# A change to a kernel

A Trainium2 kernel in raw Bass. Each change is traced through the code before it is run; then its result is given, and at the end why.

## The inputs

The reference program's inputs, by name, type and shape:

~~~text
r_dense_x: float32 [512, 128]
ids: int32 [512, 26]
tbl_0: float32 [1250, 128]
tbl_1: float32 [12500, 128]
tbl_2: float32 [1250, 128]
tbl_3: float32 [1000, 128]
tbl_4: float32 [1250, 128]
tbl_5: float32 [1250, 128]
tbl_6: float32 [125000, 128]
tbl_7: float32 [12500, 128]
tbl_8: float32 [1250, 128]
tbl_9: float32 [1000, 128]
tbl_10: float32 [1000, 128]
tbl_11: float32 [1250, 128]
tbl_12: float32 [1000, 128]
tbl_13: float32 [12500, 128]
tbl_14: float32 [12500, 128]
tbl_15: float32 [12500, 128]
tbl_16: float32 [12500, 128]
tbl_17: float32 [1250, 128]
tbl_18: float32 [12500, 128]
tbl_19: float32 [12500, 128]
tbl_20: float32 [1250, 128]
tbl_21: float32 [1250, 128]
tbl_22: float32 [1000, 128]
tbl_23: float32 [1250, 128]
tbl_24: float32 [1250, 128]
tbl_25: float32 [1000, 128]
W_top1: float32 [479, 512]
b_top1: float32 [512]
W_top2: float32 [512, 256]
b_top2: float32 [256]
W_top3: float32 [256, 1]
~~~

## The kernel

This version passes the check below. Lines that stand in the diff are not repeated here, as marked.

~~~python
from contextlib import ExitStack
import concourse.bass as bass
from concourse import mybir
F32 = mybir.dt.float32
F32R = mybir.dt.float32r
I32 = mybir.dt.int32
ALU = mybir.AluOpType
ACT = mybir.ActivationFunctionType
P = 128
TILES = 4
BATCH = TILES * P
FIELDS = 26
SLOTS = FIELDS + 1
# ... lines 14 to 48 stand in the diff
    (26, 24, [(0, 1, 2)]),
    (4, 0, [(8, 8, 3), (1, 0, 4), (0, 1, 4)]),
    (8, 0, [(1, 0, 8), (0, 1, 8)]),
    (24, 16, [(1, 0, 3), (0, 1, 8)]),
    (16, 0, [(1, 0, 11), (0, 1, 16)]),
]
def pack_order():
    order = []
    for g0, f0, dims in PACKS:
        box = [(f0, g0)]
        for step_g, step_f, count in dims:
            box = [(f + n * step_f, g + n * step_g) for f, g in box for n in range(count)]
        order += box
    return order
# ... lines 63 to 79 stand in the diff
        def sem(name):
# ... lines 81 to 99 stand in the diff
        w1_sb = sb("w1_sb", [P, PAIR_CHUNKS + 1, H1])
        w2_sb = sb("w2_sb", [P, N1, H2])
        w3_sb = sb("w3_sb", [P, N2])
        b1_sb = sb("b1_sb", [P, N1])
        b2_sb = sb("b2_sb", [P, N2])
        h1 = sb("h1", [P, N1, P])
        h2 = sb("h2", [P, N2, P])
        y = sb("y", [1, BATCH])
        turn_ps = ctx.enter_context(nc.psum_tensor("turn_ps", [P, 2, 512], F32))
# ... lines 109 to 134 stand in the diff
        pairs_turned = sem("pairs_turned")
        pairs_saved = [sem("pairs_saved_dve"), sem("pairs_saved_act")]
        h1_done = sem("h1_done")
        h1_saved = [sem("h1_saved_dve"), sem("h1_saved_act")]
        h2_done = sem("h2_done")
        h2_saved = [sem("h2_saved_dve"), sem("h2_saved_act")]
# ... lines 141 to 384 stand in the diff
                dve.wait_ge(dots_ready, t + 1)
                at = 0
                for g, f, dims in PACKS:
                    n = 1
                    for _, _, count in dims:
                        n *= count
                    src = bass.AP(tensor=dots[:].tensor, offset=g * 32 + f,
                                  ap=[[SLOTS * 32, P]] + [[32 * step_g + step_f, count]
                                                          for step_g, step_f, count in dims])
                    names = "abc"[:len(dims)]
# ... lines 395 to 510 stand in the diff
    from concourse.bass_utils import run_bass_kernel_spmd
    row_of = {}
    for i in range(SLOTS):
        for j in range(i + 1, SLOTS):
            row_of[i, j] = len(row_of)
    order = [row_of[tuple(sorted((SLOT_FIELDS[f], SLOT_FIELDS[g])))] for f, g in pack_order()]
    w1_in = np.asarray(inputs["W_top1"])
    w1 = np.zeros(((PAIR_CHUNKS + 1) * P, H1), w1_in.dtype)
    w1[:PAIRS] = w1_in[np.array(order)]
# ... lines 520 to 528 stand in the diff
        "w2": inputs["W_top2"],
# ... lines 530 to 536 stand in the diff
    for name, a in arrays.items():
        given[f"{name}_dram"] = np.ascontiguousarray(a)
# ... lines 539 to 545 stand in the diff
~~~

## The check

Each version is built for the chip and then run in the instruction-level simulator with its race detector on. The run must end, and the outputs must be finite and agree with the reference within bounds. A version can fail by a data race, a semaphore race, a deadlock, NaN or inf, wrong values, a read of memory that it has not written, or a refusal by the build. The simulator fills memory that was never written with NaN and refuses most reads of bytes that still belong to an earlier tile.

## Change 1, to the kernel above

~~~diff
--- before.py
+++ after.py
@@ -14,35 +14,28 @@
 D = 128
 VOCAB = [1250, 12500, 1250, 1000, 1250, 1250, 125000, 12500, 1250, 1000, 1000, 1250, 1000,
          12500, 12500, 12500, 12500, 1250, 12500, 12500, 1250, 1250, 1000, 1250, 1250, 1000]
-EARLY_FIELDS = [3, 9, 10, 12, 22]
-LATE_FIELDS = [25, 0, 2, 4]
-ONEHOT_FIELDS = EARLY_FIELDS + LATE_FIELDS
-GATHER_FIELDS = [f for f in range(FIELDS) if f not in ONEHOT_FIELDS]
-SLOT_FIELDS = EARLY_FIELDS + [FIELDS] + LATE_FIELDS + GATHER_FIELDS
-NE = len(EARLY_FIELDS)
-NL = len(LATE_FIELDS)
-NO = len(ONEHOT_FIELDS)
+LOOK_FIELDS = [3, 9, 10, 12, 22, 25, 0, 2, 4, 5]
+GATHER_FIELDS = [f for f in range(FIELDS) if f not in LOOK_FIELDS]
+NL = len(LOOK_FIELDS)
 NG = len(GATHER_FIELDS)
-DENSE = NE
-KNOWN = NO + 1
-ROWS = 125
-CHUNKS = [VOCAB[f] // ROWS for f in ONEHOT_FIELDS]
-CHUNK0 = [sum(CHUNKS[:i]) for i in range(NO)]
+DENSE = NL
+SLOT_FIELDS = LOOK_FIELDS + [FIELDS] + GATHER_FIELDS
+CHUNKS = [-(-VOCAB[f] // P) for f in LOOK_FIELDS]
+CHUNK0 = [sum(CHUNKS[:i]) for i in range(NL + 1)]
 MAX_CHUNKS = max(CHUNKS)
-HELD = 4
-MADE = 3
-GROUP_SIZES = [4, 4, 4, 3, 2]
-GROUPS = [range(sum(GROUP_SIZES[:i]), sum(GROUP_SIZES[:i + 1])) for i in range(len(GROUP_SIZES))]
-NGROUPS = len(GROUPS)
-HALF_GROUPS = [range(2), range(2, NGROUPS)]
-HALVES = [slice(0, GROUPS[1].stop), slice(GROUPS[1].stop, NG)]
-JQ = P // 4
-QB = JQ // 2
+CHUNK_KINDS = sorted(set(CHUNKS))
+ACT_CHUNKS = 1
+RING = 16
+HELD = 3
+GROUP = 4
+NGROUPS = NG // GROUP
 H1 = 512
 H2 = 256
 N1 = H1 // P
 N2 = H2 // P
 N1_DVE = N1 - 1
+JQ = P // 4
+QB = JQ // 2
 PACKS = [
     (1, 0, [(2, 2, 13)]),
     (2, 0, [(4, 4, 6), (1, 0, 2), (0, 1, 2)]),
@@ -63,17 +56,9 @@
 PAIRS = SLOTS * (SLOTS - 1) // 2
 assert sorted(pack_order()) == [(f, g) for f in range(SLOTS) for g in range(f + 1, SLOTS)]
 PAIR_CHUNKS = -(-PAIRS // P)
-LATE_AFTER = {"gram": [NE], "pairs": [NE + 1], "layer1": [NE + 2, NE + 3]}
-MAKE_BEFORE = {"dots": [NE, NE + 1], "pairs_t": [NE + 2], "h1": [NE + 3]}
-TURN_AFTER = {1: ["late"], 2: [0, 1], 3: [2], 4: [3, 4]}
-WX_AFTER, W1_AFTER, W2_AFTER = HELD, NE + 1, NE + 3
-RELOAD_AFTER = {NE + 1: 0, NE + 2: 1}
-START_GROUPS = [4]
-KEEP_CLOCK = 4
-NEXT_AFTER = {"gram": [0], "pairs": [1], "layer1": [2, 3]}
-def slot(i):
-    return i if i < NE else i + 1
-def build(nc, ids_gather, ids_late_in, ids_onehot, x, tables, w1, b1, w2, b2, w3, out):
+def turn_index(t, g):
+    return 1 + t * NGROUPS + g
+def build(nc, ids_gather, ids_look, x, tables, looks, w1, b1, w2, b2, w3, out):
     with ExitStack() as ctx:
         def sb(name, shape, dt=F32):
             return ctx.enter_context(nc.sbuf_tensor(name, shape, dt))
@@ -81,19 +66,19 @@
             return ctx.enter_context(nc.semaphore(name))
         ident = sb("ident", [P, P])
         zeros = sb("zeros", [P, P])
-        row_ids = sb("row_ids", [P, 2, MAX_CHUNKS])
-        ids_now = sb("ids_now", [P, NG], I32)
-        ids_late = sb("ids_late", [P, NL], I32)
+        row_ids = sb("row_ids", [P, len(CHUNK_KINDS), MAX_CHUNKS])
+        minus_ids = sb("minus_ids", [P, len(CHUNK_KINDS), MAX_CHUNKS])
+        ids_rows = sb("ids_rows", [P, TILES * NG], I32)
         ids_wide = sb("ids_wide", [P, HELD, BATCH], I32)
         table = sb("table", [P, HELD, MAX_CHUNKS, D])
         high = sb("high", [P, HELD, MAX_CHUNKS, D], F32R)
-        low = sb("low", [P, MADE, MAX_CHUNKS, D], F32R)
-        onehot = sb("onehot", [P, MADE, MAX_CHUNKS, BATCH], F32R)
-        rows = sb("rows", [P, NG, D])
-        rows_late = sb("rows_late", [P, NL, D])
+        low = sb("low", [P, HELD, MAX_CHUNKS, D], F32R)
+        onehot = sb("onehot", [P, RING, BATCH], F32R)
+        apart = sb("apart", [P, BATCH])
+        rows = sb("rows", [P, TILES * NG, D])
         x_rows = sb("x_rows", [P, TILES, D])
-        known = sb("known", [P, KNOWN, BATCH])
-        vecs = sb("vecs", [P, P, SLOTS])
+        dense = sb("dense", [P, BATCH])
+        vecs = sb("vecs", [P, BATCH, SLOTS])
         dots = sb("dots", [P, SLOTS, 32])
         pairs = sb("pairs", [P, PAIR_CHUNKS * P])
         pairs_t = sb("pairs_t", [P, PAIR_CHUNKS, P])
@@ -109,26 +94,25 @@
         look_ps = ctx.enter_context(nc.psum_tensor("look_ps", [P, 2, 512], F32))
         gram_ps = ctx.enter_context(nc.psum_tensor("gram_ps", [P, 2, 512], F32))
         mlp_ps = ctx.enter_context(nc.psum_tensor("mlp_ps", [P, 2, 512], F32))
-        ids_landed = [sem("ids_landed_a"), sem("ids_landed_b")]
-        ids_late_landed = sem("ids_late_landed")
-        wide_landed = [sem(f"wide_landed{i}") for i in range(NO)]
-        x_landed = sem("x_landed")
-        table_landed = [sem(f"table_landed{i}") for i in range(NO)]
-        wx_landed, w1_landed, w2_landed, small_landed = sem("wx_landed"), sem("w1_landed"), sem("w2_landed"), sem("small_landed")
-        rows_landed = [sem(f"rows_landed{g}") for g in range(NGROUPS)]
-        rows_late_landed = sem("rows_late_landed")
-        group_begun = sem("group_begun")
+        ids_landed = sem("ids_landed")
+        wide_landed = [sem(f"wide_landed{i}") for i in range(NL)]
+        table_landed = [sem(f"table_landed{i}") for i in range(NL)]
+        x_landed, w1_landed, w2_landed, small_landed = sem("x_landed"), sem("w1_landed"), sem("w2_landed"), sem("small_landed")
+        rows_landed = [[sem(f"rows_landed{t}_{g}") for g in range(NGROUPS)] for t in range(TILES)]
         blank = sem("blank")
         consts_ready = sem("consts_ready")
         zeros_ready = sem("zeros_ready")
+        minus_ready = sem("minus_ready")
         high_ready = sem("high_ready")
         low_ready = sem("low_ready")
-        onehot_ready = sem("onehot_ready")
+        hot_dve = sem("hot_dve")
+        hot_act = sem("hot_act")
+        apart_ready = sem("apart_ready")
+        chunk_used = sem("chunk_used")
+        look_saved = sem("look_saved")
         turned = sem("turned")
         turn_saved = sem("turn_saved")
-        looked = sem("looked")
-        look_saved = sem("look_saved")
-        known_placed = sem("known_placed")
+        dense_saved = sem("dense_saved")
         gram_done = sem("gram_done")
         dots_ready = sem("dots_ready")
         pairs_packed = sem("pairs_packed")
@@ -141,244 +125,236 @@
         y_done = sem("y_done")
         y_saved = sem("y_saved")
         out_landed = sem("out_landed")
-        ids_tiles = ids_gather.rearrange("(t p) f -> t p f", p=P)
-        h_cols = [slice(n * P, (n + 1) * P) for n in range(4)]
-        def samples(i):
-            return slice(0 if i < NE else P, BATCH)
-        def table_of(i):
-            return table[0:ROWS, i % HELD, 0:CHUNKS[i], :]
-        def high_of(i):
-            return high[0:ROWS, i % HELD, 0:CHUNKS[i], :]
-        def low_of(i):
-            return low[0:ROWS, i % MADE, 0:CHUNKS[i], :]
-        def table_dma(eng, i):
-            eng.dma_start(table_of(i), tables[ONEHOT_FIELDS[i]].rearrange("(p k) d -> p k d", p=ROWS)
-                          ).then_inc(table_landed[i], 16)
-        def wide_dma(eng, i):
-            eng.dma_start(ids_wide[:, i % HELD, :],
-                          ids_onehot[i * BATCH:(i + 1) * BATCH].rearrange("(o n) -> o n", o=1)
-                          .to_broadcast([P, BATCH])).then_inc(wide_landed[i], 16)
+        def part(ring, i):
+            return ring[:, i % HELD, 0:CHUNKS[i], :]
+        def kind(i):
+            return CHUNK_KINDS.index(CHUNKS[i])
+        def dve_chunks(i):
+            return CHUNKS[i] - ACT_CHUNKS
+        DVE_CHUNK0 = [sum(dve_chunks(j) for j in range(i)) for i in range(NL + 1)]
+        def h1_cols(n):
+            return mlp_ps[:, n // N1_DVE, (n % N1_DVE) * P:(n % N1_DVE + 1) * P]
+        def tile_vecs(t, slots):
+            return vecs[:, t * P:(t + 1) * P, slots]
         block = ctx.enter_context(nc.Block())
         @block.sync
         def _(sp):
-            def reload_ids(t, h):
-                for g in HALF_GROUPS[h]:
-                    sp.wait_ge(rows_landed[g], t * (16 * len(GROUPS[g])) + 16 * len(GROUPS[g]))
-                sp.dma_start(ids_now[:, HALVES[h]], ids_tiles[t + 1, :, HALVES[h]]).then_inc(ids_landed[h], 16)
-            sp.dma_start(ids_late[:], ids_late_in).then_inc(ids_late_landed, 16)
-            table_dma(sp, 0)
-            for h in range(2):
-                sp.dma_start(ids_now[:, HALVES[h]], ids_tiles[0, :, HALVES[h]]).then_inc(ids_landed[h], 16)
-            for i in range(1, HELD):
-                wide_dma(sp, i)
-                table_dma(sp, i)
+            def wide_dma(i):
+                if i >= HELD:
+                    sp.wait_ge(hot_dve, DVE_CHUNK0[i - HELD + 1])
+                    sp.wait_ge(hot_act, (i - HELD + 1) * ACT_CHUNKS)
+                sp.dma_start(ids_wide[:, i % HELD, :],
+                             ids_look[i * BATCH:(i + 1) * BATCH].rearrange("(o n) -> o n", o=1)
+                             .to_broadcast([P, BATCH])).then_inc(wide_landed[i], 16)
+            def table_dma(i):
+                if i >= HELD:
+                    sp.wait_ge(low_ready, i - HELD + 1)
+                sp.dma_start(part(table, i), looks[i].rearrange("(p k) d -> p k d", p=P)
+                             ).then_inc(table_landed[i], 16)
+            sp.dma_start(ids_rows[:], ids_gather).then_inc(ids_landed, 16)
+            wide_dma(0)
+            table_dma(0)
+            wide_dma(1)
+            table_dma(1)
+            sp.dma_start(x_rows[:], x.rearrange("(t p) d -> p t d", p=P)).then_inc(x_landed, 16)
+            wide_dma(2)
+            table_dma(2)
+            for i in range(HELD, NL):
+                wide_dma(i)
+                table_dma(i)
+            sp.dma_start(w1_sb[:].rearrange("p c n -> p (c n)"), w1).then_inc(w1_landed, 16)
             sp.dma_start(b1_sb[:], b1).then_inc(small_landed, 16)
             sp.dma_start(b2_sb[:], b2).then_inc(small_landed, 16)
             sp.dma_start(w3_sb[:], w3).then_inc(small_landed, 16)
-            for i in range(HELD, NO):
-                sp.wait_ge(onehot_ready, CHUNK0[i - HELD + 1])
-                wide_dma(sp, i)
-                sp.wait_ge(low_ready, i - HELD + 1)
-                table_dma(sp, i)
-                if i in RELOAD_AFTER:
-                    reload_ids(0, RELOAD_AFTER[i])
-                if i == WX_AFTER:
-                    sp.dma_start(w1_sb[:, PAIR_CHUNKS, :], w1[:, PAIR_CHUNKS * H1:]).then_inc(wx_landed, 16)
-                if i == W1_AFTER:
-                    sp.dma_start(w1_sb[:, 0:PAIR_CHUNKS, :].rearrange("p c n -> p (c n)"), w1[:, 0:PAIR_CHUNKS * H1]
-                                 ).then_inc(w1_landed, 16)
-                if i == W2_AFTER:
-                    sp.dma_start(w2_sb[:], w2.rearrange("(n p) m -> p n m", p=P)).then_inc(w2_landed, 16)
-            with sp.Fori(1, TILES - 1) as t:
-                for h in range(2):
-                    reload_ids(t, h)
+            sp.dma_start(w2_sb[:], w2.rearrange("(n p) m -> p n m", p=P)).then_inc(w2_landed, 16)
             sp.wait_ge(y_saved, TILES)
             sp.dma_start(out.rearrange("b o -> o b"), y[:]).then_inc(out_landed, 16)
             sp.wait_ge(out_landed, 16)
         @block.gpsimd
         def _(pool):
+            for n, chunks in enumerate(CHUNK_KINDS):
+                nc.gpsimd.iota(row_ids[:, n, 0:chunks], pattern=[[1, chunks]], base=0, channel_multiplier=chunks,
+                               allow_small_or_imprecise_dtypes=True).then_inc(consts_ready, 1)
             nc.gpsimd.memset(ident[:], 0.0).then_inc(blank, 1)
             pool.wait_ge(blank, 1)
             nc.gpsimd.affine_select(out=ident[:], in_=ident[:], compare_op=ALU.not_equal, fill=1.0, base=0,
                                     pattern=[[-1, P]], channel_multiplier=1).then_inc(consts_ready, 1)
-            for i, n in enumerate((8, 10)):
-                nc.gpsimd.iota(row_ids[:, i, 0:n], pattern=[[1, n]], base=0, channel_multiplier=n,
-                               allow_small_or_imprecise_dtypes=True).then_inc(consts_ready, 1)
-            def gather_tile(t, first):
-                for h in range(2):
-                    pool.wait_ge(ids_landed[h], t * 16 + 16)
-                    for g in HALF_GROUPS[h]:
-                        if not first:
-                            pool.wait_ge(turned, t * NGROUPS + (g + 3 - NGROUPS))
-                            pool.sem_inc(group_begun, 1)
-                        for i in GROUPS[g]:
-                            nc.gpsimd.indirect_dma_start(
-                                rows[:, i, :], None, tables[GATHER_FIELDS[i]],
-                                bass.IndirectOffsetOnAxis(ap=ids_now[:, i:i + 1], axis=0)
-                            ).then_inc(rows_landed[g], 16)
-            pool.wait_ge(ids_late_landed, 16)
-            for i in range(NL):
-                nc.gpsimd.indirect_dma_start(
-                    rows_late[:, i, :], None, tables[LATE_FIELDS[i]],
-                    bass.IndirectOffsetOnAxis(ap=ids_late[:, i:i + 1], axis=0)).then_inc(rows_late_landed, 16)
-            gather_tile(0, True)
-            with pool.Fori(1, TILES) as t:
-                gather_tile(t, False)
+            pool.wait_ge(ids_landed, 16)
+            for t in range(TILES):
+                for i in range(NG):
+                    nc.gpsimd.indirect_dma_start(
+                        rows[:, t * NG + i, :], None, tables[GATHER_FIELDS[i]],
+                        bass.IndirectOffsetOnAxis(ap=ids_rows[:, t * NG + i:t * NG + i + 1], axis=0)
+                    ).then_inc(rows_landed[t][i // GROUP], 16)
         @block.tensor
         def _(pe):
             def look_up(i):
                 if i >= 2:
                     pe.wait_ge(look_saved, i - 1)
                 pe.wait_ge(high_ready, i + 1)
-                products = [(part[:, k, :], k) for part in (high_of(i), low_of(i)) for k in range(CHUNKS[i])]
-                for n, (rows_of_table, k) in enumerate(products):
-                    if n < CHUNKS[i]:
-                        pe.wait_ge(onehot_ready, CHUNK0[i] + k + 1)
-                    elif n == CHUNKS[i]:
+                out_ps = look_ps[:, i % 2, :]
+                if i == 0:
+                    steps = [("high", k) for k in range(CHUNKS[i])] + [("low", k) for k in range(CHUNKS[i])]
+                else:
+                    steps = [(name, k) for k in range(CHUNKS[i]) for name in ("high", "low")]
+                for n, (name, k) in enumerate(steps):
+                    if name == "high":
+                        if k < dve_chunks(i):
+                            pe.wait_ge(hot_dve, DVE_CHUNK0[i] + k + 1)
+                        else:
+                            pe.wait_ge(hot_act, i * ACT_CHUNKS + k - dve_chunks(i) + 1)
+                    elif k == 0:
                         pe.wait_ge(low_ready, i + 1)
-                    mm = nc.tensor.matmul(look_ps[:, i % 2, samples(i)], rows_of_table,
-                                          onehot[0:ROWS, i % MADE, k, samples(i)],
-                                          start=(n == 0), stop=(n == len(products) - 1))
-                mm.then_inc(looked, 1)
-            def turn_group(t, u):
-                pe.wait_ge(turn_saved, t * NGROUPS + (u + 1))
-                pe.wait_ge(rows_landed[u], t * (16 * len(GROUPS[u])) + 16 * len(GROUPS[u]))
-                for n, i in enumerate(GROUPS[u]):
-                    mm = nc.tensor.transpose(turn_ps[:, u % 2, n * P:(n + 1) * P], rows[:, i, :], ident[:])
+                    weights = part(high if name == "high" else low, i)[:, k, :]
+                    mm = nc.tensor.matmul(out_ps, weights, onehot[:, (CHUNK0[i] + k) % RING, :],
+                                          start=(n == 0), stop=(n == len(steps) - 1))
+                    if name == "low":
+                        mm.then_inc(chunk_used, 1)
+            def turn_x():
+                pe.wait_ge(x_landed, 16)
+                for i in range(TILES):
+                    mm = nc.tensor.transpose(turn_ps[:, 0, i * P:(i + 1) * P], x_rows[:, i, :], ident[:])
                 mm.then_inc(turned, 1)
-            pe.wait_ge(zeros_ready, 1)
-            for b in range(2):
-                for q in range(0, QB, 4):
-                    nc.tensor.matmul(gram_ps[:, b, q * SLOTS:(q + 4) * SLOTS], zeros[:], zeros[:, 0:4 * SLOTS],
-                                     start=True, stop=True)
-            pe.wait_ge(consts_ready, 3)
-            pe.wait_ge(x_landed, 16)
-            for i in range(TILES):
-                mm = nc.tensor.transpose(turn_ps[:, 0, i * P:(i + 1) * P], x_rows[:, i, :], ident[:])
-            mm.then_inc(turned, 1)
-            for i in range(NE):
-                look_up(i)
-                for u in TURN_AFTER.get(i, []):
-                    if u == "late":
-                        pe.wait_ge(rows_late_landed, 16 * NL)
-                        for n in range(NL):
-                            mm = nc.tensor.transpose(turn_ps[:, 1, n * P:(n + 1) * P], rows_late[:, n, :], ident[:])
-                        mm.then_inc(turned, 1)
-                    else:
-                        turn_group(0, u)
-            def between(t, step, first, last):
-                if not last:
-                    for u in NEXT_AFTER[step]:
-                        turn_group(t + 1, u)
-                if first:
-                    for i in LATE_AFTER.get(step, []):
-                        look_up(i)
-            def layer2(done):
-                for m in range(N2):
-                    for n in range(N1):
-                        if m == 0:
-                            if n < N1_DVE:
-                                pe.wait_ge(h1_saved[0], done * N1_DVE + (n + 1 - N1_DVE))
-                            else:
-                                pe.wait_ge(h1_saved[1], done)
-                        mm = nc.tensor.matmul(look_ps[:, m, 0:P], w2_sb[:, n, m * P:(m + 1) * P],
-                                              h1[:, n, :], start=(n == 0), stop=(n == N1 - 1))
-                    mm.then_inc(h2_done, 1)
-            def layer3(done):
-                for m in range(N2):
-                    pe.wait_ge(h2_saved[m], done)
-                    mm = nc.tensor.matmul(look_ps[0:1, 0, P:2 * P], w3_sb[:, m:m + 1], h2[:, m, :],
-                                          start=(m == 0), stop=(m == N2 - 1))
-                mm.then_inc(y_done, 1)
-            def tile(t, first, last):
-                if not first:
-                    for u in START_GROUPS[:-1]:
-                        turn_group(t, u)
-                if not first:
+            def turn(t, g):
+                n = turn_index(t, g)
+                pe.wait_ge(turn_saved, n - 1)
+                if n == 2:
+                    pe.wait_ge(dense_saved, 1)
+                pe.wait_ge(rows_landed[t][g], 16 * GROUP)
+                for i in range(GROUP):
+                    mm = nc.tensor.transpose(turn_ps[:, n % 2, i * P:(i + 1) * P],
+                                             rows[:, t * NG + g * GROUP + i, :], ident[:])
+                mm.then_inc(turned, 1)
+            def gram(t):
+                pe.wait_ge(turn_saved, turn_index(t, NGROUPS - 1) + 1)
+                if t > 0:
+                    pe.wait_ge(pairs_saved[0], t)
+                    pe.wait_ge(pairs_saved[1], t)
+                for b in range(2):
+                    for q in range(QB):
+                        for j in range(4):
+                            v = vecs[:, t * P + j * JQ + b * QB + q, :]
+                            mm = nc.tensor.matmul(gram_ps[32 * j:32 * j + SLOTS, b, q * SLOTS:(q + 1) * SLOTS],
+                                                  v, v, start=True, stop=True)
+                mm.then_inc(gram_done, 1)
+            def layer1_dense(t):
+                if t > 0:
                     pe.wait_ge(h1_saved[0], t * N1_DVE)
                     pe.wait_ge(h1_saved[1], t)
                 for n in range(N1):
-                    nc.tensor.matmul(mlp_ps[:, n // N1_DVE, h_cols[n % N1_DVE]], w1_sb[:, PAIR_CHUNKS, n * P:(n + 1) * P],
-                                     known[:, DENSE, bass.ts(t, P)], start=(n % N1_DVE == 0), stop=False,
+                    nc.tensor.matmul(h1_cols(n), w1_sb[:, PAIR_CHUNKS, n * P:(n + 1) * P],
+                                     dense[:, t * P:(t + 1) * P], start=(n % N1_DVE == 0), stop=False,
                                      skip_group_check=True)
-                if last:
-                    for _ in range(KEEP_CLOCK):
-                        nc.tensor.matmul(look_ps[:, 0, 2 * P:3 * P], zeros[:], zeros[:], start=True, stop=True)
-                if not first:
-                    turn_group(t, START_GROUPS[-1])
-                pe.wait_ge(known_placed, t + 1)
-                pe.wait_ge(turn_saved, t * NGROUPS + NGROUPS + 2)
-                for b in range(2):
-                    for q in range(QB):
-                        for j in range(4):
-                            v = vecs[:, j * JQ + b * QB + q, :]
-                            mm = nc.tensor.matmul(gram_ps[32 * j:32 * j + SLOTS, b, q * SLOTS:(q + 1) * SLOTS],
-                                                  v, v, start=True, stop=True)
-                mm.then_inc(gram_done, 1)
-                if not first:
-                    layer2(t)
-                between(t, "gram", first, last)
+            def turn_pairs(t):
                 pe.wait_ge(pairs_packed, t + 1)
                 for c in range(PAIR_CHUNKS):
                     mm = nc.tensor.transpose(gram_ps[:, c // 2, (c % 2) * P:(c % 2 + 1) * P],
                                              pairs[:, c * P:(c + 1) * P], ident[:])
                     if c in (1, PAIR_CHUNKS - 1):
                         mm.then_inc(pairs_turned, 1)
-                between(t, "pairs", first, last)
-                if not first:
-                    layer3(t)
-                if first:
-                    pe.wait_ge(w1_landed, 16)
+            def layer1(t):
                 for n in range(N1):
                     for c in range(PAIR_CHUNKS):
                         if n == 0 and c % 2 == 0:
                             pe.wait_ge(pairs_saved[c // 2], t + 1)
-                        mm = nc.tensor.matmul(mlp_ps[:, n // N1_DVE, h_cols[n % N1_DVE]], w1_sb[:, c, n * P:(n + 1) * P],
+                        mm = nc.tensor.matmul(h1_cols(n), w1_sb[:, c, n * P:(n + 1) * P],
                                               pairs_t[:, c, :], start=False, stop=(c == PAIR_CHUNKS - 1),
                                               skip_group_check=True)
                     if n >= N1_DVE - 1:
                         mm.then_inc(h1_done, 1)
-                between(t, "layer1", first, last)
-            pe.wait_ge(wx_landed, 16)
-            tile(0, True, False)
-            pe.wait_ge(look_saved, NO)
+            def layer2(t):
+                for m in range(N2):
+                    for n in range(N1):
+                        if m == 0:
+                            if n < N1_DVE:
+                                pe.wait_ge(h1_saved[0], t * N1_DVE + n + 1)
+                            else:
+                                pe.wait_ge(h1_saved[1], t + 1)
+                        mm = nc.tensor.matmul(look_ps[:, m, 0:P], w2_sb[:, n, m * P:(m + 1) * P],
+                                              h1[:, n, :], start=(n == 0), stop=(n == N1 - 1))
+                    mm.then_inc(h2_done, 1)
+            def layer3(t):
+                if t > 0:
+                    pe.wait_ge(y_saved, t)
+                for m in range(N2):
+                    pe.wait_ge(h2_saved[m], t + 1)
+                    mm = nc.tensor.matmul(look_ps[0:1, 0, P:2 * P], w3_sb[:, m:m + 1], h2[:, m, :],
+                                          start=(m == 0), stop=(m == N2 - 1))
+                mm.then_inc(y_done, 1)
+            def keep_clock(count):
+                for _ in range(count):
+                    nc.tensor.matmul(look_ps[:, 1, 2 * P:3 * P], zeros[:], zeros[:], start=True, stop=True)
+            pe.wait_ge(zeros_ready, 1)
+            for b in range(2):
+                for q in range(0, QB, 4):
+                    nc.tensor.matmul(gram_ps[:, b, q * SLOTS:(q + 4) * SLOTS], zeros[:], zeros[:, 0:4 * SLOTS],
+                                     start=True, stop=True)
+            look_up(0)
+            look_up(1)
+            pe.wait_ge(consts_ready, len(CHUNK_KINDS) + 1)
+            turn_x()
+            for i in range(2, NL):
+                look_up(i)
+                if i >= NL - NGROUPS:
+                    turn(0, i - (NL - NGROUPS))
+            turn(1, 0)
+            pe.wait_ge(look_saved, NL)
+            pe.wait_ge(w1_landed, 16)
+            layer1_dense(0)
+            gram(0)
+            turn(1, 1)
+            turn(1, 2)
+            turn(1, 3)
+            turn_pairs(0)
+            layer1(0)
             pe.wait_ge(w2_landed, 16)
             pe.wait_ge(small_landed, 48)
-            with pe.Fori(1, TILES - 1) as t:
-                tile(t, False, False)
-            tile(TILES - 1, False, True)
-            pe.wait_ge(y_saved, TILES - 1)
-            layer2(TILES)
-            layer3(TILES)
+            gram(1)
+            layer2(0)
+            layer1_dense(1)
+            layer3(0)
+            turn_pairs(1)
+            layer1(1)
+            for g in range(NGROUPS):
+                turn(2, g)
+            gram(2)
+            layer2(1)
+            layer1_dense(2)
+            layer3(1)
+            turn_pairs(2)
+            layer1(2)
+            turn(3, 0)
+            turn(3, 1)
+            layer2(2)
+            layer3(2)
+            layer1_dense(3)
+            turn(3, 2)
+            keep_clock(4)
+            turn(3, 3)
+            gram(3)
+            keep_clock(8)
+            turn_pairs(3)
+            layer1(3)
+            layer2(3)
+            layer3(3)
         @block.vector
         def _(dve):
             copy = nc.vector.tensor_copy
-            def make_look_up(i):
+            def make_low(i):
+                dve.wait_ge(high_ready, i + 1)
+                if i >= HELD:
+                    dve.wait_ge(chunk_used, CHUNK0[i - HELD + 1])
+                nc.vector.tensor_tensor(part(low, i), part(table, i), part(high, i).bitcast(F32), ALU.subtract
+                                        ).then_inc(low_ready, 1)
+            def make_hot(i):
                 dve.wait_ge(wide_landed[i], 16)
-                if i >= MADE:
-                    dve.wait_ge(looked, i - MADE + 1)
-                for k in range(CHUNKS[i]):
-                    nc.vector.tensor_scalar(onehot[:, i % MADE, k, samples(i)], ids_wide[:, i % HELD, samples(i)],
-                                            row_ids[:, (CHUNKS[i] - 8) // 2, k:k + 1], None, ALU.is_equal
-                                            ).then_inc(onehot_ready, 1)
-                dve.wait_ge(high_ready, i + 1)
-                nc.vector.tensor_tensor(low_of(i), table_of(i), high_of(i).bitcast(F32), ALU.subtract
-                                        ).then_inc(low_ready, 1)
-            def late_look_ups(step):
-                for i in MAKE_BEFORE.get(step, []):
-                    make_look_up(i)
-            nc.vector.memset(zeros[:], 0.0).then_inc(zeros_ready, 1)
-            nc.vector.memset(pairs[:, PAIRS:], 0.0)
-            dve.wait_ge(consts_ready, 3)
-            for i in range(NE):
-                make_look_up(i)
-            def save_h2(done):
-                dve.wait_ge(h2_done, done * 2 - 1)
-                nc.vector.tensor_scalar(h2[:, 0, :], look_ps[:, 0, 0:P], b2_sb[:, 0:1], 0.0, ALU.add,
-                                        ALU.max).then_inc(h2_saved[0], 1)
-            def tile(t, first, last):
-                if first:
-                    late_look_ups("dots")
+                for k in range(dve_chunks(i)):
+                    c = CHUNK0[i] + k
+                    if c >= RING:
+                        dve.wait_ge(chunk_used, c - RING + 1)
+                    nc.vector.tensor_scalar(onehot[:, c % RING, :], ids_wide[:, i % HELD, :],
+                                            row_ids[:, kind(i), k:k + 1], None, ALU.is_equal).then_inc(hot_dve, 1)
+            def pack(t):
                 dve.wait_ge(gram_done, t + 1)
                 nc.vector.transpose(dots[:], gram_ps[:, :, 0:QB * SLOTS].rearrange("p h (q g) -> p g h q", g=SLOTS)
                                     ).then_inc(dots_ready, 1)
@@ -395,116 +371,143 @@
                     dst = pairs[:, at:at + n]
                     if len(dims) > 1:
                         dst = dst.rearrange(f"p ({' '.join(names)}) -> p {' '.join(names)}",
-                                            **{x: d[2] for x, d in zip(names, dims)})
+                                            **{a: d[2] for a, d in zip(names, dims)})
                     ins = copy(dst, src)
                     at += n
                 ins.then_inc(pairs_packed, 1)
-                if first:
-                    late_look_ups("pairs_t")
-                else:
-                    save_h2(t)
+            def save_pairs(t):
                 dve.wait_ge(pairs_turned, t * 2 + 1)
                 copy(pairs_t[:, 0:2, :], gram_ps[:, 0, 0:2 * P].rearrange("p (c b) -> p c b", c=2)
                      ).then_inc(pairs_saved[0], 1)
-                if first:
-                    late_look_ups("h1")
+            def save_h1(t):
                 dve.wait_ge(h1_done, t * 2 + 1)
                 for n in range(N1_DVE):
-                    nc.vector.tensor_scalar(h1[:, n, :], mlp_ps[:, 0, h_cols[n]], b1_sb[:, n:n + 1],
+                    nc.vector.tensor_scalar(h1[:, n, :], h1_cols(n), b1_sb[:, n:n + 1],
                                             0.0, ALU.add, ALU.max).then_inc(h1_saved[0], 1)
+            def save_h2(t):
+                dve.wait_ge(h2_done, t * 2 + 1)
+                nc.vector.tensor_scalar(h2[:, 0, :], look_ps[:, 0, 0:P], b2_sb[:, 0:1], 0.0, ALU.add,
+                                        ALU.max).then_inc(h2_saved[0], 1)
+            nc.vector.memset(zeros[:], 0.0).then_inc(zeros_ready, 1)
+            nc.vector.memset(pairs[:, PAIRS:], 0.0)
+            dve.wait_ge(consts_ready, len(CHUNK_KINDS))
+            for n, chunks in enumerate(CHUNK_KINDS):
+                nc.vector.tensor_scalar(minus_ids[:, n, 0:chunks], row_ids[:, n, 0:chunks], -1.0, None, ALU.mult
+                                        ).then_inc(minus_ready, 1)
+            make_hot(0)
+            make_low(0)
+            for i in range(1, NL):
+                make_low(i)
+                make_hot(i)
+                if i == 2:
+                    dve.wait_ge(turned, 1)
+                    copy(dense[:], turn_ps[:, 0, :]).then_inc(dense_saved, 1)
             dve.wait_ge(small_landed, 48)
-            tile(0, True, False)
-            with dve.Fori(1, TILES - 1) as t:
-                tile(t, False, False)
-            tile(TILES - 1, False, True)
-            save_h2(TILES)
+            pack(0)
+            save_pairs(0)
+            save_h1(0)
+            for t in range(1, TILES):
+                pack(t)
+                if t < TILES - 1:
+                    save_h2(t - 1)
+                    save_pairs(t)
+                    save_h1(t)
+                    if t == TILES - 2:
+                        save_h2(t)
+            save_pairs(TILES - 1)
+            save_h1(TILES - 1)
+            save_h2(TILES - 1)
         @block.scalar
         def _(act):
             copy = nc.scalar.copy
-            wide_dma(act, 0)
-            act.dma_start(x_rows[:], x.rearrange("(t p) d -> p t d", p=P)).then_inc(x_landed, 16)
-            def spread(bank, n):
-                return bank[:, 0:n * P].rearrange("p (s b) -> p b s", b=P)
             def make_high(i):
                 act.wait_ge(table_landed[i], 16)
                 if i >= HELD:
-                    act.wait_ge(looked, i - HELD + 1)
-                copy(high_of(i), table_of(i)).then_inc(high_ready, 1)
-            def save_look_up(i):
-                act.wait_ge(looked, i + 1)
-                copy(known[:, slot(i), samples(i)], look_ps[:, i % 2, samples(i)]).then_inc(look_saved, 1)
-            def place(t, slots):
-                return copy(vecs[:, :, slots], known[:, slots, bass.ts(t, P)].rearrange("p s b -> p b s"))
-            def save_group(t, u):
-                act.wait_ge(turned, t * NGROUPS + (u + 3))
-                copy(vecs[:, :, KNOWN + GROUPS[u].start:KNOWN + GROUPS[u].stop],
-                     spread(turn_ps[:, u % 2, :], len(GROUPS[u]))).then_inc(turn_saved, 1)
-            make_high(0)
-            act.wait_ge(turned, 1)
-            copy(known[:, DENSE, :], turn_ps[:, 0, :]).then_inc(turn_saved, 1)
-            make_high(1)
-            for i in range(NE):
-                make_high(i + 2)
-                if i == NE - 1:
-                    act.wait_ge(look_saved, NE - 1)
-                    place(0, slice(0, NE - 1))
-                save_look_up(i)
-                for u in TURN_AFTER.get(i, []):
-                    if u == "late":
-                        act.wait_ge(turned, 2)
-                        copy(vecs[:, :, NE + 1:KNOWN], spread(turn_ps[:, 1, :], NL)).then_inc(turn_saved, 1)
-                    else:
-                        save_group(0, u)
-            act.wait_ge(turn_saved, 1)
-            act.wait_ge(look_saved, NE)
-            place(0, slice(NE - 1, NE + 1)).then_inc(known_placed, 1)
-            def between(t, step, first, last):
-                if not last:
-                    for u in NEXT_AFTER[step]:
-                        save_group(t + 1, u)
-                if first:
-                    for i in LATE_AFTER.get(step, []):
-                        save_look_up(i)
-            def save_h2(done):
-                act.wait_ge(h2_done, done * 2)
+                    act.wait_ge(chunk_used, CHUNK0[i - HELD + 1])
+                copy(part(high, i), part(table, i)).then_inc(high_ready, 1)
+            def make_hot(i):
+                act.wait_ge(wide_landed[i], 16)
+                for n in range(ACT_CHUNKS):
+                    k = dve_chunks(i) + n
+                    c = CHUNK0[i] + k
+                    if c >= RING:
+                        act.wait_ge(chunk_used, c - RING + 1)
+                    if i * ACT_CHUNKS + n > 0:
+                        act.wait_ge(hot_act, i * ACT_CHUNKS + n)
+                    nc.scalar.activation(apart[:], ids_wide[:, i % HELD, :], ACT.Abs,
+                                         bias=minus_ids[:, kind(i), k:k + 1]).then_inc(apart_ready, 1)
+                    act.wait_ge(apart_ready, i * ACT_CHUNKS + n + 1)
+                    nc.scalar.activation(onehot[:, c % RING, :], apart[:], ACT.Relu, bias=1.0, scale=-1.0
+                                         ).then_inc(hot_act, 1)
+            def save_look(i):
+                act.wait_ge(chunk_used, CHUNK0[i + 1])
+                copy(vecs[:, :, i], look_ps[:, i % 2, :]).then_inc(look_saved, 1)
+            def save_turn(t, g):
+                n = turn_index(t, g)
+                s = NL + 1 + g * GROUP
+                act.wait_ge(turned, n + 1)
+                copy(tile_vecs(t, slice(s, s + GROUP)), turn_ps[:, n % 2, :].rearrange("p (s b) -> p b s", b=P)
+                     ).then_inc(turn_saved, 1)
+            def save_pairs(t):
+                act.wait_ge(pairs_turned, t * 2 + 2)
+                copy(pairs_t[:, 2, :], gram_ps[:, 1, 0:P]).then_inc(pairs_saved[1], 1)
+            def save_h1(t):
+                act.wait_ge(h1_done, t * 2 + 2)
+                nc.scalar.activation(h1[:, N1_DVE, :], h1_cols(N1_DVE), ACT.Relu,
+                                     bias=b1_sb[:, N1_DVE:N1]).then_inc(h1_saved[1], 1)
+            def save_h2(t):
+                act.wait_ge(h2_done, t * 2 + 2)
                 nc.scalar.activation(h2[:, 1, :], look_ps[:, 1, 0:P], ACT.Relu,
                                      bias=b2_sb[:, 1:2]).then_inc(h2_saved[1], 1)
-            def save_y(t, done):
-                act.wait_ge(y_done, done)
-                copy(y[:, bass.ts(t, P)], look_ps[0:1, 0, P:2 * P]).then_inc(y_saved, 1)
-            def tile(t, first, last):
-                if first:
-                    for i in range(NE + 2, NO):
-                        make_high(i)
-                if not first:
-                    for u in START_GROUPS:
-                        save_group(t, u)
-                if not last:
-                    act.wait_ge(gram_done, t + 1)
-                    if not first:
-                        place(t + 1, slice(0, KNOWN)).then_inc(known_placed, 1)
-                if not first:
-                    save_h2(t)
-                between(t, "gram", first, last)
-                act.wait_ge(pairs_turned, t * 2 + 2)
-                copy(pairs_t[:, 2, :], gram_ps[:, 1, 0:P]).then_inc(pairs_saved[1], 1)
-                between(t, "pairs", first, last)
-                if not first:
-                    save_y(t - 1, t)
-                act.wait_ge(h1_done, t * 2 + 2)
-                nc.scalar.activation(h1[:, N1_DVE, :], mlp_ps[:, 1, h_cols[0]], ACT.Relu,
-                                     bias=b1_sb[:, N1_DVE:N1]).then_inc(h1_saved[1], 1)
-                between(t, "layer1", first, last)
-                if first:
-                    act.wait_ge(look_saved, NO)
-                    place(t + 1, slice(0, KNOWN)).then_inc(known_placed, 1)
+            def save_y(t):
+                act.wait_ge(y_done, t + 1)
+                copy(y[:, t * P:(t + 1) * P], look_ps[0:1, 0, P:2 * P]).then_inc(y_saved, 1)
+            act.wait_ge(minus_ready, len(CHUNK_KINDS))
+            make_hot(0)
+            make_high(0)
+            make_high(1)
+            make_hot(1)
+            make_high(2)
+            for i in range(2, NL):
+                save_look(i - 2)
+                if i == 2:
+                    act.wait_ge(turned, 1)
+                    copy(vecs[:, :, DENSE], turn_ps[:, 0, :]).then_inc(turn_saved, 1)
+                make_hot(i)
+                if i + 1 < NL and i + 1 >= HELD:
+                    make_high(i + 1)
+                if i - 1 >= NL - NGROUPS:
+                    save_turn(0, i - 1 - (NL - NGROUPS))
+            save_look(NL - 2)
+            save_look(NL - 1)
+            save_turn(0, NGROUPS - 1)
+            save_turn(1, 0)
+            save_turn(1, 1)
+            save_turn(1, 2)
+            save_turn(1, 3)
             act.wait_ge(small_landed, 48)
-            tile(0, True, False)
-            with act.Fori(1, TILES - 1) as t:
-                tile(t, False, False)
-            tile(TILES - 1, False, True)
-            save_h2(TILES)
-            save_y(TILES - 1, TILES)
+            save_pairs(0)
+            save_h1(0)
+            save_h2(0)
+            save_y(0)
+            save_pairs(1)
+            save_h1(1)
+            for g in range(NGROUPS):
+                save_turn(2, g)
+            save_h2(1)
+            save_y(1)
+            save_pairs(2)
+            save_h1(2)
+            save_turn(3, 0)
+            save_turn(3, 1)
+            save_h2(2)
+            save_y(2)
+            save_turn(3, 2)
+            save_turn(3, 3)
+            save_pairs(3)
+            save_h1(3)
+            save_h2(3)
+            save_y(3)
 def kernel(**inputs):
     import numpy as np
     import concourse.bacc as bacc
@@ -520,9 +523,8 @@
     w1[PAIR_CHUNKS * P:] = w1_in[PAIRS:]
     ids = np.asarray(inputs["ids"])
     arrays = {
-        "ids_gather": ids[:, GATHER_FIELDS],
-        "ids_late": ids[:P, LATE_FIELDS],
-        "ids_onehot": ids[:, ONEHOT_FIELDS].T.reshape(-1),
+        "ids_gather": ids[:, GATHER_FIELDS].reshape(TILES, P, NG).transpose(1, 0, 2).reshape(P, -1),
+        "ids_look": ids[:, LOOK_FIELDS].T.reshape(-1),
         "x": inputs["r_dense_x"],
         "w1": w1.reshape(PAIR_CHUNKS + 1, P, H1).transpose(1, 0, 2).reshape(P, -1),
         "b1": np.asarray(inputs["b_top1"]).reshape(N1, P).T,
@@ -530,7 +532,12 @@
         "b2": np.asarray(inputs["b_top2"]).reshape(N2, P).T,
         "w3": np.asarray(inputs["W_top3"]).reshape(N2, P).T,
     }
-    for f in range(FIELDS):
+    for i, f in enumerate(LOOK_FIELDS):
+        rows = np.asarray(inputs[f"tbl_{f}"])
+        padded = np.zeros((CHUNKS[i] * P, D), rows.dtype)
+        padded[:VOCAB[f]] = rows
+        arrays[f"tbl_{f}"] = padded
+    for f in GATHER_FIELDS:
         arrays[f"tbl_{f}"] = inputs[f"tbl_{f}"]
     nc = bacc.Bacc("TRN2", target_bir_lowering=False, num_devices=1)
     given, dram = {}, {}
@@ -539,7 +546,7 @@
         dram[name] = nc.dram_tensor(f"{name}_dram", given[f"{name}_dram"].shape,
                                     mybir.dt.from_np(given[f"{name}_dram"].dtype), kind="ExternalInput").ap()
     out = nc.dram_tensor("out_dram", (BATCH, 1), F32, kind="ExternalOutput").ap()
-    build(nc, dram["ids_gather"], dram["ids_late"], dram["ids_onehot"], dram["x"], [dram[f"tbl_{f}"] for f in range(FIELDS)],
-          dram["w1"], dram["b1"], dram["w2"], dram["b2"], dram["w3"], out)
+    build(nc, dram["ids_gather"], dram["ids_look"], dram["x"], {f: dram[f"tbl_{f}"] for f in GATHER_FIELDS},
+          [dram[f"tbl_{f}"] for f in LOOK_FIELDS], dram["w1"], dram["b1"], dram["w2"], dram["b2"], dram["w3"], out)
     result = run_bass_kernel_spmd(nc, [given], core_ids=[0])
     return result.results[0]["out_dram"]
~~~

### Trace

**Step 1, the hunks in order.**
- Constants: ten `LOOK_FIELDS`, `NG`=16, `RING`=16, `HELD`=3, `GROUP`=4. `CHUNKS` rounds up by 128, and `GROUP_SIZES`, `MADE` and the late tables go.
- Buffers: `minus_ids`, `ids_rows`, `apart` and `dense` are new, `onehot` is a ring, and `rows` and `vecs` cover all four tiles.
- Semaphores: `rows_landed[t][g]`, `hot_dve`, `hot_act`, `apart_ready`, `chunk_used`, `minus_ready`, `dense_saved`.
- SP: loads with slot waits. Pool: iotas first, then 64 gathers.
- PE: look-ups, turns, gram and layers unrolled.
- DVE and ACT: ACT makes one chunk per field, and both engines read the turned x.
- Host: padded tables, relaid ids, new arguments.

**Step 2, sizes.** `CHUNKS` = six 8s and four 10s. `CHUNK0` = 0,8,16,24,32,40,48,58,68,78,88, and `CHUNK_KINDS` = [8,10]. SBUF bytes per partition: ident and zeros 1024, id constants 160, `ids_rows` 256, `ids_wide` 6144, table/high/low 46080, `onehot` 32768, `apart` 2048, `rows` 32768, `x_rows` and `dense` 4096, `vecs` 55296, `dots` 3456, pairs 3072, weights and biases 12320, h1/h2/y 5120. The total is 204608 against about 212,800, leaving about 8,200. PSUM is four tensors of two banks, exactly eight.

**Step 3, do table rows meet one-hot rows?** Iota gives `p*chunks+k`. The table view `"(p k) d -> p k d"` puts row `p*chunks+k` at [p,k]. Hosts pad to 1024 or 1280 rows with zeros, so no partition is unwritten. ACT computes |id − row| with `minus_ids`, then Relu(1 − that), which is 1 only at equality and 0 elsewhere. Small integers are exact in fp32. The ScalarE formula is func(scale*in+bias), so the affine part agrees. The float bias 1.0 is an ordinary operand in hardware terms; the builder's handling of it is not printed. The outputs are float32r, as `high` already is.

**Step 4, constants.** DVE waits `consts_ready` 2. Pool issues two iotas, then memset, then the select behind `blank`, so the first two increments are the iotas. PE waits 3 before `ident` is used. ACT waits `minus_ready` 2 before any bias read. `apart` is rewritten only after `hot_act` ≥ i, and read only after `apart_ready` ≥ i+1, so both directions have waits.

**Step 5, the one-hot ring.** `chunk_used` rises on each low matmul, in chunk order. Chunk c waits for c−15. Field 0: DVE makes chunks 0..6, ACT makes 7. PE waits `hot_dve` 1..7 and `hot_act` 1, then `low_ready` 1. Field 2: chunks 16..22 wait 1..7 and ACT's 23 waits 8. Field 9: DVE 78..86 wait 63..71, ACT 87 waits 72. Each count says that slot's previous occupant has had both products. Field 0 runs all highs before lows, and the increment still sits on lows.

**Step 6, held slots.** Table reload i waits `low_ready` i−2, and each low followed `high_ready`, so both readers of field i−3 are done. `ids_wide` reload waits `hot_dve` at `DVE_CHUNK0[i-2]` and `hot_act` i−2, covering both readers. High and low rewrite at `chunk_used` ≥ `CHUNK0[i-2]`. At i=3 that is 8. These hold.

**Step 7, deadlock in the look-up phase.** First trip: ACT makes hot 0, high 0, high 1, hot 1, high 2. PE can finish fields 0 and 1, then `turn_x`. ACT then saves look 0 and takes `turned` 1. Middle, ACT i=6: save_look(4) needs 40, hot 6 needs 42. PE's `look_up(5)` needs `look_saved` 4 and `high_ready` 6, both supplied, so 42 is reached. ACT i=7: hot needs 52, and `look_up(6)` needs `look_saved` 5, supplied; then save_turn(0,0) needs the turn behind `look_up(6)`, with `hot_act` 7 ready. Last, i=9: hot needs 72 inside `look_up(8)`, whose `look_saved` 7 is met. save_turn(0,2) follows PE's turn after field 8, with `hot_act` 9 done. No cycle appears.

**Step 8, turn banks.** `turn_index(0,0)`=1 uses bank 1 and waits 0. Index 2 uses bank 0, waits `turn_saved` 1 and `dense_saved` 1. Index 3 waits 2, which includes save 1. Index 16 waits 15. The count is always that of the same bank's previous save. `gram(0)` waits 5 and `look_saved` 10 precedes it, so all 27 slots of tile 0 are written. `gram(3)` waits 17.

**Step 9, two readers of one bank?** ACT does `copy(vecs[:, :, DENSE], turn_ps[:, 0, :])` and DVE does `copy(dense[:], turn_ps[:, 0, :])`. Both wait only `turned` 1. The DVE copy follows `make_hot(2)`, and ACT's follows save_look(0). No semaphore orders one against the other. Both are reads, so no value can be lost by memory order, and PE's overwrite waits for both. The Trainium skill's PSUM page, however, says that two engines on one bank and quadrant collide even when both read. That is a genuine chip hazard. Whether the race detector counts two reads is not shown by the code. This stays open as the main risk.

**Step 10, the MLP phase.** `gram(t)` waits both `pairs_saved` t before overwriting `gram_ps`. `layer1_dense(1)` waits `h1_saved` 3 and 1. Its start flags fall on n=0 (bank 0) and n=3 (bank 1); n=1,2 find cleared bits and overwrite. h1 is rewritten by save_h1(1) only after `layer1(1)`, behind `layer2(0)` in PE order. h2 is likewise rewritten behind `layer3(0)`.

**Step 11, `look_ps` bank 0.** Could `layer2(1)` write while ACT reads y of tile 0? `layer1(1)` earlier waited `pairs_saved[1]` ≥ 2, an ACT increment after save_y(0). Tiles 2 and 3 repeat this with 3 and 4. `layer3` writes bank 0 only after `h2_saved[0]`. `keep_clock` writes bank 1, after `layer3(2)` waited `h2_saved[1]` ≥ 3; the later eight precede `layer2(3)`. ACT's y read is in bank 0. Separate banks hold.

**Step 12, engine orders late.** ACT: pairs 1, h1 1, four turns of tile 2, h2 1, y 1, pairs 2, h1 2, turns (3,0),(3,1), h2 2, y 2, turns (3,2),(3,3), pairs 3. PE issues the producers in that same order. DVE: pack 2, h2 1, pairs 2, h1 2, h2 2 (`h2_done` 5 from `layer2(2)`), pack 3 (`gram_done` 4). It agrees, and the last save_y gives `y_saved` 4 for SP.

**Step 13, gathers and host.** Tile t's ids sit at columns t*16+i after the transpose. Each group has four DMAs, so 64 is the full count. `w1` keeps dense rows at chunk 3; the pair order follows the new `SLOT_FIELDS`.

**Step 14, weighing.** Slot counts, ring waits and values all close. The only unclosed place is the shared read of `turn_ps` bank 0, which would be a B if reads are counted. The riskiest new write, `turn(0,1)` over that bank, is closed by `pe.wait_ge(dense_saved, 1)`. A pass is the forecast, with B behind it.

Verdict before the run: it passes the check (chance of passing: 70 in 100).

### Result

The version failed with a data race.

~~~text
PsumBankConflict: PSUM bank conflict (core 0): Activation READ(turn_ps) and the earlier DVE READ(turn_ps) both use PSUM bank 0, partitions 0-31, and nothing orders them: the earlier instruction is DVE instruction #29 and engine Activation is only synchronized with DVE instructions through #20.
Prior Instruction I-1455 : DVE TensorCopy wait:S[turned]>=1 out=[dt.float32@dense_set:[[512, 128], [1, 512]]] in=[dt.float32@turn_ps_set:[[1024, 128], [1, 512]]]  update:S[dense_saved]++1
Current Instruction I-1692 : ACT TensorCopy wait:S[turned]>=1 out=[dt.float32@vecs_set+10:[[13824, 128], [27, 512]]] in=[dt.float32@turn_ps_set:[[1024, 128], [1, 512]]]  update:S[turn_saved]++1
~~~

## Trying a fix

Step 9 found this: DVE #29, the `dense` copy, and ACT's I-1692, the `DENSE` copy, both read bank 0 of `turn_ps` after `turned` 1. ACT knows DVE only through #20. It must wait for `dense_saved`, which DVE's copy already raises.

~~~diff
--- before.py
+++ after.py
@@ -473,4 +473,5 @@
                 if i == 2:
                     act.wait_ge(turned, 1)
+                    act.wait_ge(dense_saved, 1)
                     copy(vecs[:, :, DENSE], turn_ps[:, 0, :]).then_inc(turn_saved, 1)
                 make_hot(i)
~~~

The wait puts ACT's read after DVE's. The new risk is a cycle, but before its copy DVE needs only `high_ready` 3, `chunk_used` 7 and `turned` 1, and ACT has by then supplied highs 0 to 2 and hots 0 and 1. No buffer or count changes. The other shared banks are separated by PE's waits on both readers' saves. A later fault that the stop hid remains possible. Chance of passing: 85 in 100.

The patched version passed the check.

The pass confirms that nothing else stops the check; the patched version was not run on a chip. The patch cures the fault. It gives up the overlap of the two copies, which the rule forbids, and also ACT's freedom to copy first, which the rule allows. PE's own wait on `dense_saved` is now implied by `turn_saved` 1. "It must wait" is too strong: DVE waiting for `turn_saved` 1 also orders them. DVE "needs only" omits `consts_ready` and `wide_landed`.

## Why change 1 failed

The Trainium skill's PSUM page decides the case: it measured ScalarE-read against VectorE-read on one bank and quadrant as `PSUM_COLLISION`, mostly with wrong data.

On a chip, copies that overlap in time would raise that error and could return wrong data; the version was not run there.

The first kernel read the turned x only on ACT, into `known[:, DENSE, :]`, so there was no second reader.

The trace in hindsight. Step 9 found the exact pair and the missing order, and it cited the collision rule. It then held that "no value can be lost by memory order" and left open "Whether the race detector counts two reads". Step 14 turned that open point into a forecast of a pass.

Two things already printed outweighed the doubt. The check fails a version on a data race, though it does not say which accesses count, and the cited rule covers reads against reads. A conflict reported on missing order does not need the copies to overlap in time.

Following `turned` back through `look_up(1)` to `hot_dve` 14 would have shown that ACT's knowledge of DVE stops before field 2. Steps 7 and 8 hold on the points the repair rests on: the look-up phase supplies what both copies need, and the turn waits guard the bank.

To carry over. When a change adds a second engine's copy out of a PSUM bank, look for waits that order the two readers, directly or through a third engine. A shared producer wait alone does not order them, and ScalarE and VectorE reads of one bank and quadrant collide when they come at the same time.
